# A change to a kernel

A Trainium2 kernel in raw Bass. Each change is traced through the code before it is run; then its result is given, and at the end why.

## The inputs

From the reference program:

~~~python
kernel_name = 'mk_rec_standalone_d1_rec_r8_cf6735'
_drawn_inputs = setup_inputs
def setup_inputs(seed: int=0):
    np.random.seed(seed)
    _w = jnp.asarray
    def _rec_inputs():
        import jax
        import jax.numpy as jnp
        _rk = jax.random.key(seed)
        r_sparse_embed = -0.000928989 + 1.00043 * jax.random.normal(jax.random.fold_in(_rk, 1), (512, 32, 16), jnp.float32)
        return r_sparse_embed
    r_sparse_embed = _rec_inputs()
    def _L0_rec_setup():
        import jax, jax.numpy as jnp
        import numpy as np
        NUM_FIELD = 32
        EMBED_DIM = 16
        BATCH = 256
        def _cin(x0, conv_params, split_flags):
            B, _, D = x0.shape
            x = x0
            results = []
            for (W, b), split in zip(conv_params, split_flags):
                h = x.shape[1]
                z = jnp.einsum('bhd,bmd->bhmd', x, x0).reshape(B, h * x0.shape[1], D)
                xk = jax.nn.relu(jnp.einsum('oc,bcd->bod', W, z) + b[None, :, None])
                if split:
                    half = xk.shape[1] // 2
                    x, xk = (xk[:, :half], xk[:, half:])
                else:
                    x = xk
                results.append(xk)
            return jnp.sum(jnp.concatenate(results, axis=1), axis=2)
        key = jax.random.key(seed)
        ks = jax.random.split(key, 6)
        def xavier(k, shape):
            fan_in, fan_out = (shape[1], shape[0])
            lim = np.sqrt(6.0 / (fan_in + fan_out))
            return jax.random.uniform(k, shape, jnp.float32, -lim, lim)
        sparse_embed = jax.random.normal(ks[0], (BATCH, NUM_FIELD, EMBED_DIM), jnp.float32)
        W1 = xavier(ks[1], (128, NUM_FIELD * 32))
        W2 = xavier(ks[2], (128, NUM_FIELD * 64))
        W3 = xavier(ks[3], (128, NUM_FIELD * 64))
        Wo = jax.random.normal(ks[4], (1, 256), jnp.float32) * np.sqrt(2.0 / (256 + 1))
        return {'sparse_embed': sparse_embed, 'W1': W1, 'b1': jnp.zeros((128,), jnp.float32), 'W2': W2, 'b2': jnp.zeros((128,), jnp.float32), 'W3': W3, 'b3': jnp.zeros((128,), jnp.float32), 'Wo': Wo, 'bo': jnp.zeros((1,), jnp.float32)}
    _L0_rec_all = _L0_rec_setup()
    _L0_rec_in = {k: v for k, v in _L0_rec_all.items() if k in ('W1', 'b1', 'W2', 'b2', 'W3', 'b3', 'Wo', 'bo')}
    del _L0_rec_all
    return {'r_sparse_embed': r_sparse_embed, 'L0_rec_W1': _L0_rec_in['W1'], 'L0_rec_b1': _L0_rec_in['b1'], 'L0_rec_W2': _L0_rec_in['W2'], 'L0_rec_b2': _L0_rec_in['b2'], 'L0_rec_W3': _L0_rec_in['W3'], 'L0_rec_b3': _L0_rec_in['b3'], 'L0_rec_Wo': _L0_rec_in['Wo'], 'L0_rec_bo': _L0_rec_in['bo']}
def setup_inputs(seed=0):
    import zlib
    import numpy as np
    out = dict(_drawn_inputs(seed))
    spreads = {'L0_rec_b1': (0.0, 0.1), 'L0_rec_b2': (0.0, 0.1), 'L0_rec_b3': (0.0, 0.1)}
    factors = {}
    for name, (base, spread) in spreads.items():
        noise = np.random.default_rng([zlib.crc32(name.encode()), seed]).standard_normal(out[name].shape)
        drawn = base * np.exp(spread * noise) if base else spread * noise
        out[name] = jnp.asarray(drawn.astype(out[name].dtype))
    for name, factor in factors.items():
        out[name] = (out[name] * factor).astype(out[name].dtype)
    return out
~~~

## The kernel

This version passes the check below. Parts that the changes do not touch are left out, as marked.

~~~python
from contextlib import ExitStack
import concourse.bass as bass
from concourse import mybir
F32 = mybir.dt.float32
F32R = mybir.dt.float32r
ALU = mybir.AluOpType
ACT = mybir.ActivationFunctionType
AX_X = mybir.AxisListType.X
P = 128
Q = 32
D = 16
BATCH = 512
N = BATCH * D
CH = 512
NCHUNK = N // CH
SAMPLES = CH // D
EARLY = BATCH - SAMPLES
HALF = 64
X_HALF = {1: slice(0, HALF), 2: slice(HALF, P)}
RESULTS = {1: slice(HALF, P), 2: slice(0, HALF), 3: slice(0, P)}
GT = 4
RING = 3
SPLIT = {1: (2,), 2: (3, 3, 3, 3), 3: (3, 3, 3, 3)}
BY_DVE = {1: (1,), 2: (1, 0, 1, 0), 3: (1, 0, 1, 0)}
ZX_BANK = {0: 1, 1: 0, 3: 1, 5: 0, 7: 1}
X_TILE = {1: 2, 2: 3, 3: 3}
POOL_TILE = {1: 3, 2: 1, 3: 1}
QUARTER = {1: 1, 2: 0, 3: 0}
ROWS = 2 * Q
PARTS = 3
ZT = 4
GROUPS = {layer: len(s) for layer, s in SPLIT.items()}
PER_ITER = sum(GROUPS.values())
DVE_PER_ITER = sum(n for by_dve in BY_DVE.values() for n in by_dve)
FIRST = {1: 0, 2: GROUPS[1], 3: GROUPS[1] + GROUPS[2]}
NATIVE_GROUPS = 3
NATIVE_CUT = 2
BSLOTS = 3
XSLOTS = 2
NAT1 = GT - SPLIT[1][0]
XT = GT + 2
XQ = GT
XREP = GT + 1
LOOP = (4, NCHUNK - 2)
LAYERS = {1: (2, 1, 3), 2: (3, 1, 2)}
W_PARTS = {1: (0,), 2: (1, 0), 3: (0, 1)}
def tile_places(layer):
    native = [(g, t) for g, s in enumerate(SPLIT[layer]) for t in range(GT - s)]
    split = [(g, t) for g, s in enumerate(SPLIT[layer]) for t in range(GT - s, GT)]
    return native, split
def split_part(layer, part):
    if layer == 1:
        return slice(0, sum(SPLIT[1]))
    middle = sum(SPLIT[layer][:GROUPS[layer] // 2])
    return (slice(0, middle), slice(middle, sum(SPLIT[layer])))[part]
def layers_of(i):
    return [layer for layer in in_order(i) if exists(i - layer + 1)]
def in_order(i):
    return LAYERS.get(i, (1, 2, 3)) if isinstance(i, int) else (1, 2, 3)
def positions(i):
    return [FIRST[layer] + g for layer in in_order(i) for g in range(GROUPS[layer])]
def groups_before(i):
    if isinstance(i, int) and (i < 2 or i > NCHUNK):
        return sum(GROUPS[layer] for k in range(i) for layer in layers_of(k))
    return i * PER_ITER + (sum(GROUPS[layer] for k in range(2) for layer in layers_of(k)) - 2 * PER_ITER)
def dve_tiles_before(i):
    if isinstance(i, int) and (i < 2 or i > NCHUNK):
        return sum(by_dve for k in range(i) for *_, by_dve in dve_tiles(k))
    return i * DVE_PER_ITER + (sum(by_dve for k in range(2) for *_, by_dve in dve_tiles(k)) - 2 * DVE_PER_ITER)
def dve_tiles(i):
    order = [(layer, g) for layer in layers_of(i) for g in range(GROUPS[layer])]
    return [(layer, g, 0 if is_native(groups_before(i) + k) else BY_DVE[layer][g])
            for k, (layer, g) in enumerate(order)]
def groups_through(layer, c):
    i = c + layer - 1
    if isinstance(i, int):
        here = layers_of(i)
        return groups_before(i) + sum(GROUPS[k] for k in here[:here.index(layer) + 1])
    return groups_before(i) + FIRST[layer] + GROUPS[layer]
def is_native(q):
    return isinstance(q, int) and q < NATIVE_GROUPS
def i_is(i, number):
    return isinstance(i, int) and i == number
def exists(chunk):
    return not isinstance(chunk, int) or 0 <= chunk < NCHUNK
def steps(i):
    found, q, e = [], groups_before(i), dve_tiles_before(i)
    for layer, g, by_dve in dve_tiles(i):
        found.append((FIRST[layer] + g, layer, g, q + len(found), e))
        e = e + by_dve
    return found
def parts_of(layer, g):
    by_dve = BY_DVE[layer][g]
    return GT - SPLIT[layer][g], GT + QUARTER[layer] - by_dve, by_dve
def slot_of(i, k):
    return (groups_before(i) + k) % RING if isinstance(i, int) else k % RING
assert groups_before(2) % RING == 0 and PER_ITER % RING == 0
def iterate(engine, body, last):
    for i in range(LOOP[0]):
        body(i)
    with engine.Fori(LOOP[0], LOOP[1]) as i:
        body(i)
    for i in range(LOOP[1], last + 1):
        body(i)
def cin_kernel(nc, xt, w1, w2, w3, cols, bo, out):
    with ExitStack() as ctx:
        def sb(name, shape, dt=F32):
            return ctx.enter_context(nc.sbuf_tensor(name, shape, dt))
        def sem(name):
            return ctx.enter_context(nc.semaphore(name))
# ... lines 111 to 119 left out
        cols_sb = sb("cols_sb", [P, 5])
        bo_sb = sb("bo_sb", [1, 1])
# ... lines 122 to 126 left out
        x_out = {layer: sb(f"x{layer}_sb", [P, CH]) for layer in (1, 2)}
        results12 = sb("results12", [P, CH])
        results3 = sb("results3", [P, CH])
        a_rep = {2: sb("a2_rep", [P, 2, CH]), 3: sb("a3_rep", [P, 2, CH])}
        z_fifth = results3
        pooled12 = sb("pooled12", [P, BATCH + SAMPLES])
        pooled3 = sb("pooled3", [P, BATCH])
        terms = sb("terms", [P, EARLY])
        ones = sb("ones", [P, 1])
        out_sb = sb("out_sb", [1, BATCH])
        def psum(name, shape):
            return ctx.enter_context(nc.psum_tensor(name, shape, F32))
        x_ps = psum("x_ps", [P, CH])
        a_ps = psum("a_ps", [P, 2, CH])
        zx_ps = psum("zx_ps", [P, 2, CH])
        y_ps = {layer: psum(f"y{layer}_ps", [P, CH]) for layer in (1, 2, 3)}
# ... lines 143 to 147 left out
        bo_loaded = sem("bo_loaded")
        w1_summed = sem("w1_summed")
        w1_rest_summed = sem("w1_rest_summed")
        w_rounded = {layer: sem(f"w{layer}_rounded") for layer in (1, 2, 3)}
        w_split = {layer: sem(f"w{layer}_split") for layer in (1, 2, 3)}
        wq_rounded = sem("wq_rounded")
        wq_made = sem("wq_made")
        x0_loaded = sem("x0_loaded")
        x_loaded = sem("x_loaded")
        b0_loaded = (sem("b0_loaded"), sem("b0_rest_loaded"))
        b_loaded = sem("b_loaded")
        x_in_psum = sem("x_in_psum")
        a_spread = {2: (sem("a2_0_spread"), sem("a2_1_spread")),
                    3: (sem("a3_0_spread"), sem("a3_1_spread"))}
        a_in_psum = {2: (sem("a2_0_in_psum"), sem("a2_1_in_psum")),
                     3: (sem("a3_0_in_psum"), sem("a3_1_in_psum"))}
        z_native_ready = sem("z_native_ready")
# ... lines 165 to 171 left out
        group_used = sem("group_used")
        x_ready = {layer: sem(f"x{layer}_ready") for layer in (1, 2)}
        results_ready = {layer: sem(f"results{layer}_ready") for layer in (1, 2, 3)}
        pooled12_done = sem("pooled12_done")
        pooled3_done = sem("pooled3_done")
        ones_set = sem("ones_set")
        terms_made = sem("terms_made")
        last_begun = sem("last_begun")
        out_summed = sem("out_summed")
        out_ready = sem("out_ready")
        out_stored = sem("out_stored")
        LAST = (NCHUNK - 1) * ROWS * CH
        X_DMAS, B_DMAS, A_DMAS = 8, 4, (2, 3)
        def bank(layer, c):
            return y_ps[2] if layer == 3 and i_is(c, NCHUNK - 1) else y_ps[layer]
        block = ctx.enter_context(nc.Block())
        @block.sync
        def _(sp):
            def rows_of(c, first, partitions, tiles):
                run = bass.AP(xt.tensor, first * CH, partitions + tiles[:-1] + [[1, LAST + tiles[-1][1]]])
                n = bass.ds(c * (ROWS * CH), tiles[-1][1])
                return run[:, n] if len(tiles) == 1 else run[:, :, n]
            def load_x(c):
                if not isinstance(c, int) or c > 1:
                    sp.wait_ge(x_loaded, (c - 1) * (16 * X_DMAS))
                place = (c % XSLOTS) * (XT * CH)
                loaded = x0_loaded if i_is(c, 0) else x_loaded
                for r in range(P // Q):
                    rows = slice(Q * r, Q * r + Q)
                    sp.dma_start(shifted[rows, bass.ds(place, GT * CH)],
                                 rows_of(c, GT * r, [[CH, Q]], [[1, GT * CH]])).then_inc(loaded, 16)
                    sp.dma_start(shifted[rows, bass.ds(place + XQ * CH, 2 * CH)].rearrange("p (t n) -> p t n", t=2),
                                 rows_of(c, Q // 2, [[CH, Q]], [[Q // 2 * CH, 2], [1, CH]])).then_inc(loaded, 16)
            def load_b(c, parts=None):
                if not isinstance(c, int) or c > 1:
                    sp.wait_ge(b_loaded, (c - 1) * (16 * B_DMAS))
                if not isinstance(c, int) or c >= BSLOTS:
                    sp.wait_ge(z_native_ready, groups_before(c))
                for j, end, loaded in parts or ((0, 8, b_loaded),):
                    size = (end - j) * CH
                    dst = b_fac[:, bass.ds((c % BSLOTS) * (8 * CH) + j * CH, size)]
                    for m in range(4):
                        sp.dma_start(dst[Q * m:Q * m + Q], rows_of(c, 8 * m + j, [[0, Q]], [[1, size]])
                                     ).then_inc(loaded, 16)
            def spread(layer, c):
                sp.wait_ge(x_ready[layer], c + 1)
                top = X_HALF[layer].start
                for k, to, rows, count in ((0, 0, 0, 2), (0, 2, 0, 2), (1, 1, 0, 2), (1, 3, 0, 1), (1, 0, 1, 1)):
                    sp.dma_start(a_rep[layer + 1][Q * to:Q * (to + count), k, :],
                                 x_out[layer][top + Q * rows:top + Q * (rows + count), :]
                                 ).then_inc(a_spread[layer + 1][k], 16)
            def load_w(layer, w, part):
                middle = nat[layer] + split_part(layer, 0).stop
                tiles = slice(0, middle) if part == 0 else slice(middle, GT * GROUPS[layer])
                sp.dma_start(w_raw[layer][:, tiles, :], w[:, tiles, :]).then_inc(w_loaded[layer][part], 16)
            load_x(0)
            sp.dma_start(w1_sb[:, 0:2 * NAT1], w1[:, 0:2 * NAT1]).then_inc(w1_loaded, 16)
            sp.dma_start(w1_sb[:, 2 * NAT1:], w1[:, 2 * NAT1:]).then_inc(w1_rest_loaded, 16)
            sp.dma_start(cols_sb[:], cols).then_inc(cols_loaded, 16)
            load_w(2, w2, 0)
            load_b(0, ((0, 4, b0_loaded[0]),))
            def body(i):
                if i_is(i, 0):
                    spread(1, 0)
                    load_b(0, ((4, 8, b0_loaded[1]),))
                    load_w(2, w2, 1)
                    load_x(1)
                    load_w(3, w3, 0)
                    return
                if i_is(i, 1):
                    spread(2, 0)
                    load_w(3, w3, 1)
                    load_x(2)
                    spread(1, 1)
                    load_b(1)
                    sp.dma_start(bo_sb[:], bo).then_inc(bo_loaded, 16)
                    load_x(3)
                    return
                if exists(i):
                    spread(1, i)
                if i_is(i, 2):
                    load_b(2)
                if exists(i + 2):
                    load_x(i + 2)
                if exists(i - 1):
                    spread(2, i - 1)
                if exists(i + 1):
                    load_b(i + 1)
            iterate(sp, body, NCHUNK)
            sp.wait_ge(out_ready, 2)
            sp.dma_start(out.rearrange("b o -> o b"), out_sb[:]).then_inc(out_stored, 16)
            sp.wait_ge(out_stored, 16)
        @block.scalar
        def _(act):
            def x_to_psum(c):
                act.wait_ge(x_loaded, c * (16 * X_DMAS))
                nc.scalar.activation(x_ps[:], shifted[:, bass.ds((c % XSLOTS) * (XT * CH) + XREP * CH, CH)], ACT.Copy
                                     ).then_inc(x_in_psum, 1)
            def a_to_psum(layer, half, c):
                act.wait_ge(a_spread[layer][half], (c + 1) * (16 * A_DMAS[half]))
                nc.scalar.activation(a_ps[:, half, :], a_rep[layer][:, half, :], ACT.Copy
                                     ).then_inc(a_in_psum[layer][half], 1)
            def y_to_sbuf(layer, c):
                act.wait_ge(group_used, groups_through(layer, c))
                if i_is(c, 0) and layer == 1:
                    act.wait_ge(cols_loaded, 16)
                if layer < 3:
                    x = X_HALF[layer]
                    nc.scalar.activation(x_out[layer][x, :], bank(layer, c)[x, :], ACT.Relu,
                                         bias=cols_sb[x, layer - 1:layer]).then_inc(x_ready[layer], 1)
                results, rows = (results12, results12, results3)[layer - 1], RESULTS[layer]
                if layer == 2:
                    act.wait_ge(pooled12_done, c + 1)
                elif not isinstance(c, int) or c > 0:
                    act.wait_ge(pooled12_done if layer == 1 else pooled3_done, c)
                nc.scalar.activation(results[rows, :], bank(layer, c)[rows, :], ACT.Relu,
                                     bias=cols_sb[rows, layer - 1:layer]).then_inc(results_ready[layer], 1)
            def round_w(layer, part):
                if layer > 1:
                    act.wait_ge(w_loaded[layer][part], 16)
                tiles = split_part(layer, part)
                nc.scalar.activation(wh[layer][:, tiles, :], w_raw[layer][:, nat[layer]:, :][:, tiles, :], ACT.Copy
                                     ).then_inc(w_rounded[layer], 1)
            act.wait_ge(w1_rest_summed, 1)
            nc.scalar.activation(wq[:], wq_raw, ACT.Copy).then_inc(wq_rounded, 1)
            round_w(1, 0)
            def body(i):
                here = {step[0]: (step, k) for k, step in enumerate(steps(i))}
                for pos in positions(i):
                    if pos in here and not is_native(here[pos][0][3]):
                        (pos, layer, g, q, e), k = here[pos]
                        slot, (native, end, by_dve) = slot_of(i, k), parts_of(layer, g)
                        act.wait_ge(z_ready, q + 1)
                        nc.scalar.activation(zh[:, slot, 0:end - native, :], z[:, slot, native:end, :], ACT.Copy
                                             ).then_inc(zh_ready, 1)
                        if by_dve:
                            act.wait_ge(zx_ready, e + 1)
                            nc.scalar.activation(zh[:, slot, end - native, :], zx_ps[:, ZX_BANK[pos], :], ACT.Copy
                                                 ).then_inc(zxh_ready, 1)
                    if i_is(i, 0):
                        if pos == 0:
                            y_to_sbuf(1, 0)
                        continue
                    if i_is(i, 1):
                        if pos == 2:
                            a_to_psum(2, 1, 0)
                            round_w(2, 1)
                        if pos == 4:
                            round_w(2, 0)
                            x_to_psum(1)
                            y_to_sbuf(2, 0)
                        if pos == 0:
                            y_to_sbuf(1, 1)
                            round_w(3, 0)
                            a_to_psum(3, 0, 0)
                            a_to_psum(3, 1, 0)
                        continue
                    if i_is(i, 2):
                        if pos == 5:
                            round_w(3, 1)
                        if pos == 7:
                            a_to_psum(2, 0, 1)
                            x_to_psum(2)
                        if pos == 0:
                            a_to_psum(2, 1, 1)
                        if pos == 2:
                            y_to_sbuf(1, 2)
                        if pos == 4:
                            a_to_psum(2, 0, 2)
                            x_to_psum(3)
                        continue
                    if pos == 0 and i_is(i, NCHUNK):
                        act.wait_ge(z_native_ready, groups_before(i))
                    if pos == 0 and exists(i - 1):
                        a_to_psum(2, 1, i - 1)
# ... lines 347 to 364 left out
        def _(pool):
            nc.gpsimd.memset(ones[:], 1.0).then_inc(ones_set, 1)
            pool.wait_ge(w1_rest_loaded, 16)
            nc.gpsimd.tensor_tensor(w_raw[1][:, NAT1:, :], w1_sb[:, 2 * NAT1:GT + NAT1, :],
                                    w1_sb[:, GT + NAT1:2 * GT, :], ALU.add).then_inc(w1_rest_summed, 1)
            def body(i):
                for k, (pos, layer, g, q, e) in enumerate(steps(i)):
                    if is_native(q):
                        continue
                    slot, (native, end, by_dve) = slot_of(i, k), parts_of(layer, g)
                    pool.wait_ge(zh_ready, q - NATIVE_GROUPS + 1)
                    nc.gpsimd.tensor_tensor(zl[:, slot, 0:end - native, :], z[:, slot, native:end, :],
                                            zh[:, slot, 0:end - native, :].bitcast(F32), ALU.subtract
                                            ).then_inc(zl_ready, 1)
            iterate(pool, body, NCHUNK + 1)
        @block.vector
        def _(dve):
            def split_w(layer, part):
                dve.wait_ge(w_rounded[layer], W_PARTS[layer].index(part) + 1)
                tiles = split_part(layer, part)
                nc.vector.tensor_tensor(wl[layer][:, tiles, :], w_raw[layer][:, nat[layer]:, :][:, tiles, :],
                                        wh[layer][:, tiles, :].bitcast(F32), ALU.subtract).then_inc(w_split[layer], 1)
            def pool_dims(results, pooled, rows, block):
                return nc.vector.tensor_reduce(pooled[rows, bass.ds(block * SAMPLES, SAMPLES)],
                                               results[rows, :].rearrange("p (b d) -> p b d", d=D),
                                               AX_X, ALU.add)
            def pool12(i):
                if exists(i):
                    dve.wait_ge(results_ready[1], i + 1)
                if exists(i - 1):
                    dve.wait_ge(results_ready[2], i)
                rows = RESULTS[1] if i_is(i, 0) else RESULTS[2] if i_is(i, NCHUNK) else slice(0, P)
                pool_dims(results12, pooled12, rows, i).then_inc(pooled12_done, 1)
            def early_samples():
                dve.wait_ge(cols_loaded, 16)
                dve.wait_ge(pooled3_done, NCHUNK - 1)
                nc.vector.tensor_scalar(terms[:], pooled3[:, 0:EARLY], cols_sb[:, 4:5], None, ALU.mult
                                        ).then_inc(terms_made, 1)
                dve.wait_ge(pooled12_done, NCHUNK + 1)
                dve.wait_ge(terms_made, 1)
                for rows, first in ((RESULTS[1], 0), (RESULTS[2], SAMPLES)):
                    nc.vector.scalar_tensor_tensor(terms[rows, :], pooled12[rows, first:first + EARLY],
                                                   cols_sb[rows, 3:4], terms[rows, :], ALU.mult, ALU.add
                                                   ).then_inc(terms_made, 1)
                dve.wait_ge(out_summed, 1)
                dve.wait_ge(bo_loaded, 16)
                nc.vector.tensor_scalar(out_sb[:, 0:EARLY], y_ps[1][0:1, 0:EARLY], bo_sb[0:1, 0:1], None, ALU.add
                                        ).then_inc(out_ready, 1)
            def pool3(c):
                dve.wait_ge(results_ready[3], c + 1)
                pool_dims(results3, pooled3, RESULTS[3], c).then_inc(pooled3_done, 1)
            def multiply(dst, factor, others):
                return nc.vector.tensor_tensor(dst, factor.unsqueeze(1).to_broadcast(list(dst.shape)), others,
                                               ALU.mult)
            def product(i, step, k):
                pos, layer, g, q, e = step
                c, slot, (native, end, by_dve) = i - (layer - 1), slot_of(i, k), parts_of(layer, g)
                if layer == 1:
                    others = shifted[:, bass.ds((c % XSLOTS) * (XT * CH), XT * CH)
                                     ].rearrange("p (t n) -> p t n", t=XT)
                    if is_native(q):
                        factor = others[:, XREP, :]
                        dve.wait_ge(x0_loaded, 16 * X_DMAS)
                    else:
                        factor = x_ps[:]
                        dve.wait_ge(x_in_psum, c)
                        dve.wait_ge(x_loaded, c * (16 * X_DMAS))
                else:
                    half, j = divmod(g, GROUPS[layer] // 2)
                    others = b_fac[:, bass.ds((c % BSLOTS) * (8 * CH) + GT * j * CH, GT * CH)
                                   ].rearrange("p (j n) -> p j n", j=GT)
                    if layer == 2 and i_is(c, 0):
                        dve.wait_ge(b0_loaded[j], 16 * B_DMAS)
                    elif layer == 2 and g == 0:
                        dve.wait_ge(b_loaded, c * (16 * B_DMAS))
                    if is_native(q):
                        factor = a_rep[layer][:, half, :]
                        dve.wait_ge(a_spread[layer][half], 16 * A_DMAS[half])
                    else:
                        factor = a_ps[:, half, :]
                        dve.wait_ge(a_in_psum[layer][half], c if layer == 2 and half == 0 else c + 1)
                if not isinstance(q, int) or q >= RING:
                    dve.wait_ge(group_used, q - (RING - 1))
                if is_native(q):
                    multiply(z[:, slot, 0:NATIVE_CUT, :], factor, others[:, 0:NATIVE_CUT, :]
                             ).then_inc(z_native_ready, 1)
                    if i_is(i, 0):
                        dve.wait_ge(w1_loaded, 16)
                        nc.vector.tensor_tensor(w_raw[1][:, 0:NAT1, :], w1_sb[:, 0:NAT1, :],
                                                w1_sb[:, NAT1:2 * NAT1, :], ALU.add).then_inc(w1_summed, 1)
                    multiply(z[:, slot, NATIVE_CUT:, :], factor, others[:, NATIVE_CUT:GT, :]).then_inc(z_ready, 1)
                    if layer == 1:
                        multiply(z_fifth[:].unsqueeze(1), factor, others[:, XQ:XQ + 1, :]).then_inc(z_fifth_ready, 1)
                    return
                pool = POOL_TILE[layer] if by_dve else native
                multiply(z[:, slot, native:end, :], factor, others[:, pool:pool + end - native, :]).then_inc(z_ready, 1)
                if by_dve:
                    done = e - 1 if pos == 1 else e
                    if not isinstance(e, int) or done > 0:
                        dve.wait_ge(zxl_ready, done)
                    bank = ZX_BANK[pos]
                    multiply(zx_ps[:, bank:bank + 1, :], factor, others[:, X_TILE[layer]:X_TILE[layer] + 1, :]
                             ).then_inc(zx_ready, 1)
                multiply(z[:, slot, 0:native, :], factor, others[:, 0:native, :]).then_inc(z_native_ready, 1)
            def subtract(i, step, k):
                pos, layer, g, q, e = step
                slot, (native, end, by_dve) = slot_of(i, k), parts_of(layer, g)
                dve.wait_ge(zxh_ready, e + 1)
                nc.vector.tensor_tensor(zl[:, slot, end - native, :], zx_ps[:, ZX_BANK[pos], :],
                                        zh[:, slot, end - native, :].bitcast(F32), ALU.subtract
                                        ).then_inc(zxl_ready, 1)
            def body(i):
                here = {s[0]: (s, k) for k, s in enumerate(steps(i))}
                before = None
                for pos in positions(i):
                    if pos in here:
                        product(i, *here[pos])
                    if before in here and before in ZX_BANK and not is_native(here[before][0][3]):
                        subtract(i, *here[before])
                    before = pos
                    if i_is(i, 0):
                        if pos == 0:
                            dve.wait_ge(wq_rounded, 1)
                            nc.vector.tensor_tensor(wq[Q:2 * Q, 0, :], wq_raw[Q:2 * Q, 0, :],
                                                    wq[Q:2 * Q, 0, :].bitcast(F32), ALU.subtract).then_inc(wq_made, 1)
                            split_w(1, 0)
                        continue
                    if i_is(i, 1):
                        if pos == 2:
                            pool12(0)
                            split_w(2, 1)
                        if pos == 0:
                            subtract(i, *here[0])
                            split_w(2, 0)
                            split_w(3, 0)
                            break
                        continue
                    if i_is(i, 2):
                        if pos == 5:
                            split_w(3, 1)
                        if pos == 8:
                            pool12(1)
                        continue
                    if pos == (4 if i_is(i, 3) else 1) and exists(i - 2):
                        pool12(i - 1)
                    if pos == (7 if i_is(i, NCHUNK + 1) else 5) and exists(i - 3):
                        pool3(i - 3)
                    if pos == 8 and i_is(i, NCHUNK + 1):
                        early_samples()
            iterate(dve, body, NCHUNK + 2)
            dve.wait_ge(out_summed, 2)
            nc.vector.tensor_scalar(out_sb[:, EARLY:], y_ps[3][0:1, 0:SAMPLES], bo_sb[0:1, 0:1], None, ALU.add
                                    ).then_inc(out_ready, 1)
        @block.tensor
        def _(pe):
            def dot(column, rows, part, first, start=False, stop=False):
                return nc.tensor.matmul(y_ps[3][0:1, 0:SAMPLES], cols_sb[rows, column:column + 1],
                                        part[rows, first:first + SAMPLES], start=start, stop=stop)
            def body(i):
                for k, (pos, layer, g, q, e) in enumerate(steps(i)):
                    if i_is(i, NCHUNK + 1) and g == GROUPS[3] - 1:
                        pe.wait_ge(ones_set, 1)
                        pe.wait_ge(terms_made, 3)
                        nc.tensor.matmul(y_ps[1][0:1, 0:EARLY], ones[:], terms[:], start=True, stop=True
                                         ).then_inc(out_summed, 1)
                        pe.wait_ge(pooled12_done, NCHUNK + 1)
                        pe.wait_ge(results_ready[3], NCHUNK - 1)
                        dot(3, RESULTS[1], pooled12, EARLY, start=True).then_inc(last_begun, 1)
                        pe.wait_ge(last_begun, 1)
                        dot(3, RESULTS[2], pooled12, EARLY + SAMPLES)
                    c, slot, (native, end, by_dve) = i - (layer - 1), slot_of(i, k), parts_of(layer, g)
                    y = bank(layer, c)[:]
                    if g == 0 and layer == 3 and i_is(c, NCHUNK - 1):
                        pe.wait_ge(results_ready[2], NCHUNK)
                    elif g == 0 and (not isinstance(c, int) or c > 0):
                        pe.wait_ge(results_ready[layer], c)
                    natives, splits = tile_places(layer)
                    if is_native(q):
                        if layer == 1:
                            pe.wait_ge(w1_summed, 1)
                        else:
                            pe.wait_ge(w_loaded[layer][0], 16)
                        pe.wait_ge(z_native_ready, q + 1)
                        for t in range(GT):
                            if t == NATIVE_CUT:
                                if layer == 1:
                                    pe.wait_ge(w1_rest_summed, 1)
                                pe.wait_ge(z_ready, q + 1)
                            weights = w_raw[layer][:, (natives + splits).index((g, t)), :]
                            mm = nc.tensor.matmul(y, weights, z[:, slot, t, :], start=(g == 0 and t == 0), stop=False)
                        if layer == 1:
                            pe.wait_ge(z_fifth_ready, c + 1)
                            mm = nc.tensor.matmul(y, wq_raw[:, 1, :], z_fifth[:], start=False, stop=True)
                        mm.then_inc(group_used, 1)
                        continue
                    if i_is(i, 1) and layer == 1:
                        pe.wait_ge(w_split[1], 1)
                        pe.wait_ge(wq_made, 1)
                    if layer == 2 and (i_is(i, 1) and g == 2 or i_is(i, 2) and g == 0):
                        pe.wait_ge(w_split[2], i)
                    if layer == 3 and i_is(i, 2) and g in (0, 2):
                        pe.wait_ge(w_split[3], g // 2 + 1)
                    by_pool = end - native - QUARTER[layer]
                    pool = POOL_TILE[layer] if by_dve else native
                    places = [(t, splits.index((g, pool + t))) for t in range(by_pool)]
                    x_part = end - native
                    x_weights = splits.index((g, X_TILE[layer])) if by_dve else None
                    pe.wait_ge(zh_ready, q - NATIVE_GROUPS + 1)
                    for t, w in places:
                        nc.tensor.matmul(y, wh[layer][:, w, :], zh[:, slot, t, :],
# ... lines 575 to 578 left out
                    if by_dve:
                        pe.wait_ge(zxh_ready, e + 1)
                        for weights in (wh, wl):
                            nc.tensor.matmul(y, weights[layer][:, x_weights, :], zh[:, slot, x_part, :],
                                             start=False, stop=False)
                    pe.wait_ge(z_native_ready, q + 1)
                    for t in range(native):
                        nc.tensor.matmul(y, w_raw[layer][:, natives.index((g, t)), :], z[:, slot, t, :],
                                         start=False, stop=False)
                    last = g == GROUPS[layer] - 1
                    pe.wait_ge(zl_ready, q - NATIVE_GROUPS + 1)
                    for t, w in places:
                        end_here = last and not by_dve and not QUARTER[layer] and t == by_pool - 1
                        mm = nc.tensor.matmul(y, wh[layer][:, w, :], zl[:, slot, t, :], start=False, stop=end_here)
                    if layer == 1:
                        mm = nc.tensor.matmul(y, wq[:, 1, :], zl[:, slot, by_pool, :], start=False,
                                              stop=(last and not by_dve))
                    if by_dve:
                        pe.wait_ge(zxl_ready, e + 1)
                        mm = nc.tensor.matmul(y, wh[layer][:, x_weights, :], zl[:, slot, x_part, :],
                                              start=False, stop=last)
                    mm.then_inc(group_used, 1)
            iterate(pe, body, NCHUNK + 1)
            pe.wait_ge(pooled3_done, NCHUNK)
            dot(4, RESULTS[3], pooled3, EARLY, stop=True).then_inc(out_summed, 1)
def tiles_on_host(w, layer):
    native, split = tile_places(layer)
    return w[:, [g * GT + t for g, t in native + split], :]
def kernel(r_sparse_embed, L0_rec_W1, L0_rec_b1, L0_rec_W2, L0_rec_b2, L0_rec_W3, L0_rec_b3,
           L0_rec_Wo, L0_rec_bo):
# ... lines 609 to 619 left out
    w1q = np.stack([np.tile(W1[:, k, (k + Q // 2) % Q].T, (4, 1))] * 2, axis=1)
    w1b[:Q, 0], w1q[2 * Q:, 0], w1q[Q:, 1] = 0, 0, 0
    def blocks(W, layer):
        w = np.asarray(W).reshape(P, 2, Q, 4, 8).transpose(3, 2, 1, 4, 0)
        w = np.stack([w[m][:, ::-1] if m % 2 else w[m] for m in range(4)])
        return tiles_on_host(w.reshape(P, 16, P), layer)
# ... lines 626 to 636 left out
    args = [nc.dram_tensor(n, a.shape, F32, kind="ExternalInput").ap() for n, a in arrays.items()]
    args.append(nc.dram_tensor("out_dram", (BATCH, 1), F32, kind="ExternalOutput").ap())
# ... lines 639 to 641 left out
~~~

## The check

Each version is built for the chip and then run in the instruction-level simulator with its race detector on. The run must end, and the outputs must be finite and agree with the reference within bounds. A version can fail by a data race, a semaphore race, a deadlock, NaN or inf, wrong values, a read of memory that it has not written, or a refusal by the build. The simulator fills memory that was never written with NaN and refuses most reads of bytes that still belong to an earlier tile. The race detector takes semaphore waits and drains, with what follows from them, as order. Queue order serves between TensorE's matmuls and transposes, except in the row-tile case below; on another engine it does not order a compute instruction's write after an earlier compute instruction's read, whatever the distance. It also counts as data races, when nothing orders them, two engines on one PSUM bank and 32-partition quadrant, reads included; two matmuls from different row tiles of one tiling mode into one bank and quadrant; and two Pool instructions in which different Q7 cores both read or both write the same 16 partitions, the cores being counted from each operand's start partition. A wait on an engine's compute instruction covers its earlier compute instructions. Most reads of SBUF or PSUM bytes last written under another tensor's name are refused, padding included.

## Change 1, to the kernel above

~~~diff
--- before.py
+++ after.py
@@ -43,6 +43,8 @@
 XREP = GT + 1
 LOOP = (4, NCHUNK - 2)
 LAYERS = {1: (2, 1, 3), 2: (3, 1, 2)}
+DIRECT = {2: 2, 3: 1}
+HALVED = 3
 W_PARTS = {1: (0,), 2: (1, 0), 3: (0, 1)}
 def tile_places(layer):
     native = [(g, t) for g, s in enumerate(SPLIT[layer]) for t in range(GT - s)]
@@ -154,7 +156,7 @@
         wq_made = sem("wq_made")
         x0_loaded = sem("x0_loaded")
         x_loaded = sem("x_loaded")
-        b0_loaded = (sem("b0_loaded"), sem("b0_rest_loaded"))
+        b_half_loaded = [(sem(f"b{c}_loaded"), sem(f"b{c}_rest_loaded")) for c in range(HALVED)]
         b_loaded = sem("b_loaded")
         x_in_psum = sem("x_in_psum")
         a_spread = {2: (sem("a2_0_spread"), sem("a2_1_spread")),
@@ -203,8 +205,8 @@
                     sp.dma_start(shifted[rows, bass.ds(place + XQ * CH, 2 * CH)].rearrange("p (t n) -> p t n", t=2),
                                  rows_of(c, Q // 2, [[CH, Q]], [[Q // 2 * CH, 2], [1, CH]])).then_inc(loaded, 16)
             def load_b(c, parts=None):
-                if not isinstance(c, int) or c > 1:
-                    sp.wait_ge(b_loaded, (c - 1) * (16 * B_DMAS))
+                if not isinstance(c, int) or c > HALVED:
+                    sp.wait_ge(b_loaded, (c - HALVED) * (16 * B_DMAS))
                 if not isinstance(c, int) or c >= BSLOTS:
                     sp.wait_ge(z_native_ready, groups_before(c))
                 for j, end, loaded in parts or ((0, 8, b_loaded),):
@@ -224,33 +226,34 @@
                 middle = nat[layer] + split_part(layer, 0).stop
                 tiles = slice(0, middle) if part == 0 else slice(middle, GT * GROUPS[layer])
                 sp.dma_start(w_raw[layer][:, tiles, :], w[:, tiles, :]).then_inc(w_loaded[layer][part], 16)
+            def load_b_half(c, j):
+                load_b(c, ((4 * j, 4 * j + 4, b_half_loaded[c][j]),))
             load_x(0)
             sp.dma_start(w1_sb[:, 0:2 * NAT1], w1[:, 0:2 * NAT1]).then_inc(w1_loaded, 16)
             sp.dma_start(w1_sb[:, 2 * NAT1:], w1[:, 2 * NAT1:]).then_inc(w1_rest_loaded, 16)
             sp.dma_start(cols_sb[:], cols).then_inc(cols_loaded, 16)
             load_w(2, w2, 0)
-            load_b(0, ((0, 4, b0_loaded[0]),))
+            load_b_half(0, 0)
+            load_b_half(0, 1)
+            load_w(2, w2, 1)
+            load_x(1)
+            load_w(3, w3, 0)
+            load_w(3, w3, 1)
+            sp.wait_ge(x_ready[1], 1)
+            load_x(2)
+            load_b_half(1, 0)
+            load_b_half(1, 1)
+            sp.wait_ge(x_ready[1], 2)
+            load_x(3)
+            sp.dma_start(bo_sb[:], bo).then_inc(bo_loaded, 16)
             def body(i):
-                if i_is(i, 0):
-                    spread(1, 0)
-                    load_b(0, ((4, 8, b0_loaded[1]),))
-                    load_w(2, w2, 1)
-                    load_x(1)
-                    load_w(3, w3, 0)
-                    return
-                if i_is(i, 1):
-                    spread(2, 0)
-                    load_w(3, w3, 1)
-                    load_x(2)
-                    spread(1, 1)
-                    load_b(1)
-                    sp.dma_start(bo_sb[:], bo).then_inc(bo_loaded, 16)
-                    load_x(3)
+                if i_is(i, 0) or i_is(i, 1):
                     return
                 if exists(i):
                     spread(1, i)
                 if i_is(i, 2):
-                    load_b(2)
+                    load_b_half(2, 0)
+                    load_b_half(2, 1)
                 if exists(i + 2):
                     load_x(i + 2)
                 if exists(i - 1):
@@ -268,17 +271,29 @@
                 nc.scalar.activation(x_ps[:], shifted[:, bass.ds((c % XSLOTS) * (XT * CH) + XREP * CH, CH)], ACT.Copy
                                      ).then_inc(x_in_psum, 1)
             def a_to_psum(layer, half, c):
-                act.wait_ge(a_spread[layer][half], (c + 1) * (16 * A_DMAS[half]))
+                if isinstance(c, int) and c < DIRECT[layer]:
+                    act.wait_ge(x_ready[layer - 1], c + 1)
+                    top = X_HALF[layer - 1].start
+                    size = (HALF, Q)[half]
+                    for to, row in (((0, 0), (HALF, 0)), ((Q, 0), (2 * Q, Q), (3 * Q, 0), (0, Q)))[half]:
+                        copy = nc.scalar.activation(a_ps[to:to + size, half, :],
+                                                    x_out[layer - 1][top + row:top + row + size, :], ACT.Copy)
+                    copy.then_inc(a_in_psum[layer][half], 1)
+                    return
+                act.wait_ge(a_spread[layer][half], (c + 1 - DIRECT[layer]) * (16 * A_DMAS[half]))
                 nc.scalar.activation(a_ps[:, half, :], a_rep[layer][:, half, :], ACT.Copy
                                      ).then_inc(a_in_psum[layer][half], 1)
-            def y_to_sbuf(layer, c):
+            def x_to_sbuf(layer, c):
                 act.wait_ge(group_used, groups_through(layer, c))
                 if i_is(c, 0) and layer == 1:
                     act.wait_ge(cols_loaded, 16)
-                if layer < 3:
-                    x = X_HALF[layer]
-                    nc.scalar.activation(x_out[layer][x, :], bank(layer, c)[x, :], ACT.Relu,
-                                         bias=cols_sb[x, layer - 1:layer]).then_inc(x_ready[layer], 1)
+                x = X_HALF[layer]
+                if isinstance(c, int) and 0 < c <= DIRECT[layer + 1]:
+                    for half in range(2):
+                        act.wait_ge(a_in_psum[layer + 1][half], c)
+                nc.scalar.activation(x_out[layer][x, :], bank(layer, c)[x, :], ACT.Relu,
+                                     bias=cols_sb[x, layer - 1:layer]).then_inc(x_ready[layer], 1)
+            def results_to_sbuf(layer, c):
                 results, rows = (results12, results12, results3)[layer - 1], RESULTS[layer]
                 if layer == 2:
                     act.wait_ge(pooled12_done, c + 1)
@@ -286,6 +301,12 @@
                     act.wait_ge(pooled12_done if layer == 1 else pooled3_done, c)
                 nc.scalar.activation(results[rows, :], bank(layer, c)[rows, :], ACT.Relu,
                                      bias=cols_sb[rows, layer - 1:layer]).then_inc(results_ready[layer], 1)
+            def y_to_sbuf(layer, c):
+                if layer < 3:
+                    x_to_sbuf(layer, c)
+                else:
+                    act.wait_ge(group_used, groups_through(layer, c))
+                results_to_sbuf(layer, c)
             def round_w(layer, part):
                 if layer > 1:
                     act.wait_ge(w_loaded[layer][part], 16)
@@ -310,25 +331,29 @@
                                                  ).then_inc(zxh_ready, 1)
                     if i_is(i, 0):
                         if pos == 0:
-                            y_to_sbuf(1, 0)
+                            x_to_sbuf(1, 0)
+                            a_to_psum(2, 0, 0)
+                            results_to_sbuf(1, 0)
+                            a_to_psum(2, 1, 0)
                         continue
                     if i_is(i, 1):
                         if pos == 2:
-                            a_to_psum(2, 1, 0)
                             round_w(2, 1)
                         if pos == 4:
                             round_w(2, 0)
                             x_to_psum(1)
-                            y_to_sbuf(2, 0)
+                            x_to_sbuf(2, 0)
+                            a_to_psum(3, 0, 0)
                         if pos == 0:
-                            y_to_sbuf(1, 1)
                             round_w(3, 0)
-                            a_to_psum(3, 0, 0)
-                            a_to_psum(3, 1, 0)
                         continue
                     if i_is(i, 2):
                         if pos == 5:
+                            a_to_psum(3, 1, 0)
+                        if pos == 6:
                             round_w(3, 1)
+                            results_to_sbuf(2, 0)
+                            y_to_sbuf(1, 1)
                         if pos == 7:
                             a_to_psum(2, 0, 1)
                             x_to_psum(2)
@@ -406,10 +431,6 @@
                     nc.vector.scalar_tensor_tensor(terms[rows, :], pooled12[rows, first:first + EARLY],
                                                    cols_sb[rows, 3:4], terms[rows, :], ALU.mult, ALU.add
                                                    ).then_inc(terms_made, 1)
-                dve.wait_ge(out_summed, 1)
-                dve.wait_ge(bo_loaded, 16)
-                nc.vector.tensor_scalar(out_sb[:, 0:EARLY], y_ps[1][0:1, 0:EARLY], bo_sb[0:1, 0:1], None, ALU.add
-                                        ).then_inc(out_ready, 1)
             def pool3(c):
                 dve.wait_ge(results_ready[3], c + 1)
                 pool_dims(results3, pooled3, RESULTS[3], c).then_inc(pooled3_done, 1)
@@ -433,16 +454,12 @@
                     half, j = divmod(g, GROUPS[layer] // 2)
                     others = b_fac[:, bass.ds((c % BSLOTS) * (8 * CH) + GT * j * CH, GT * CH)
                                    ].rearrange("p (j n) -> p j n", j=GT)
-                    if layer == 2 and i_is(c, 0):
-                        dve.wait_ge(b0_loaded[j], 16 * B_DMAS)
+                    if layer == 2 and isinstance(c, int) and c < HALVED:
+                        dve.wait_ge(b_half_loaded[c][j], 16 * B_DMAS)
                     elif layer == 2 and g == 0:
-                        dve.wait_ge(b_loaded, c * (16 * B_DMAS))
-                    if is_native(q):
-                        factor = a_rep[layer][:, half, :]
-                        dve.wait_ge(a_spread[layer][half], 16 * A_DMAS[half])
-                    else:
-                        factor = a_ps[:, half, :]
-                        dve.wait_ge(a_in_psum[layer][half], c if layer == 2 and half == 0 else c + 1)
+                        dve.wait_ge(b_loaded, (c - HALVED + 1) * (16 * B_DMAS))
+                    factor = a_ps[:, half, :]
+                    dve.wait_ge(a_in_psum[layer][half], c + 1)
                 if not isinstance(q, int) or q >= RING:
                     dve.wait_ge(group_used, q - (RING - 1))
                 if is_native(q):
@@ -459,7 +476,7 @@
                 pool = POOL_TILE[layer] if by_dve else native
                 multiply(z[:, slot, native:end, :], factor, others[:, pool:pool + end - native, :]).then_inc(z_ready, 1)
                 if by_dve:
-                    done = e - 1 if pos == 1 else e
+                    done = e - 1 if pos == 1 or pos == 5 and i_is(i, 2) else e
                     if not isinstance(e, int) or done > 0:
                         dve.wait_ge(zxl_ready, done)
                     bank = ZX_BANK[pos]
@@ -492,15 +509,19 @@
                     if i_is(i, 1):
                         if pos == 2:
                             pool12(0)
+                        if pos == 3:
                             split_w(2, 1)
+                        if pos == 4:
+                            split_w(2, 0)
                         if pos == 0:
-                            subtract(i, *here[0])
-                            split_w(2, 0)
-                            split_w(3, 0)
                             break
                         continue
                     if i_is(i, 2):
                         if pos == 5:
+                            step = [(s, k) for k, s in enumerate(steps(1)) if s[0] == 0]
+                            subtract(1, *step[0])
+                            split_w(3, 0)
+                        if pos == 7:
                             split_w(3, 1)
                         if pos == 8:
                             pool12(1)
@@ -512,6 +533,10 @@
                     if pos == 8 and i_is(i, NCHUNK + 1):
                         early_samples()
             iterate(dve, body, NCHUNK + 2)
+            dve.wait_ge(out_summed, 1)
+            dve.wait_ge(bo_loaded, 16)
+            nc.vector.tensor_scalar(out_sb[:, 0:EARLY], y_ps[1][0:1, 0:EARLY], bo_sb[0:1, 0:1], None, ALU.add
+                                    ).then_inc(out_ready, 1)
             dve.wait_ge(out_summed, 2)
             nc.vector.tensor_scalar(out_sb[:, EARLY:], y_ps[3][0:1, 0:SAMPLES], bo_sb[0:1, 0:1], None, ALU.add
                                     ).then_inc(out_ready, 1)
@@ -522,16 +547,6 @@
                                         part[rows, first:first + SAMPLES], start=start, stop=stop)
             def body(i):
                 for k, (pos, layer, g, q, e) in enumerate(steps(i)):
-                    if i_is(i, NCHUNK + 1) and g == GROUPS[3] - 1:
-                        pe.wait_ge(ones_set, 1)
-                        pe.wait_ge(terms_made, 3)
-                        nc.tensor.matmul(y_ps[1][0:1, 0:EARLY], ones[:], terms[:], start=True, stop=True
-                                         ).then_inc(out_summed, 1)
-                        pe.wait_ge(pooled12_done, NCHUNK + 1)
-                        pe.wait_ge(results_ready[3], NCHUNK - 1)
-                        dot(3, RESULTS[1], pooled12, EARLY, start=True).then_inc(last_begun, 1)
-                        pe.wait_ge(last_begun, 1)
-                        dot(3, RESULTS[2], pooled12, EARLY + SAMPLES)
                     c, slot, (native, end, by_dve) = i - (layer - 1), slot_of(i, k), parts_of(layer, g)
                     y = bank(layer, c)[:]
                     if g == 0 and layer == 3 and i_is(c, NCHUNK - 1):
@@ -599,6 +614,14 @@
                                               start=False, stop=last)
                     mm.then_inc(group_used, 1)
             iterate(pe, body, NCHUNK + 1)
+            pe.wait_ge(pooled12_done, NCHUNK + 1)
+            pe.wait_ge(results_ready[3], NCHUNK - 1)
+            dot(3, RESULTS[1], pooled12, EARLY, start=True).then_inc(last_begun, 1)
+            pe.wait_ge(ones_set, 1)
+            pe.wait_ge(terms_made, 3)
+            nc.tensor.matmul(y_ps[1][0:1, 0:EARLY], ones[:], terms[:], start=True, stop=True).then_inc(out_summed, 1)
+            pe.wait_ge(last_begun, 1)
+            dot(3, RESULTS[2], pooled12, EARLY + SAMPLES)
             pe.wait_ge(pooled3_done, NCHUNK)
             dot(4, RESULTS[3], pooled3, EARLY, stop=True).then_inc(out_summed, 1)
 def tiles_on_host(w, layer):
~~~

### Trace

**1. Hunks in order.**
- Constants `DIRECT = {2: 2, 3: 1}` and `HALVED = 3`.
- `b0_loaded` becomes `b_half_loaded[c][j]` for c in 0..2.
- `load_b` waits `b_loaded` only for c > 3, at `(c - 3) * 64`.
- The SP prologue is hoisted. `spread(1,0)`, `spread(2,0)` and `spread(1,1)` go. Waits on `x_ready[1]` at 1 and 2 stand before `load_x(2)` and `load_x(3)`.
- `a_to_psum` copies `x_out` directly into `a_ps` for early chunks, and the `a_spread` counts shift.
- `y_to_sbuf` splits into `x_to_sbuf` and `results_to_sbuf`. ACT iterations 0 to 2 are reordered.
- The DVE early `out_sb` add moves to the tail.
- For layers 2 and 3 `product` always reads `a_ps`. `done` is lowered for pos 5 of i=2.
- The DVE `split_w` and `subtract` calls move.
- The PE output matmuls move after the loop.

**2. Group numbering.** GROUPS is 1, 4, 4 and FIRST is 0, 1, 5.
- i=0: pos 0, q0 (native).
- i=1, order (2,1,3): pos 1..4 are q1, q2 (native), q3, q4; pos 0 is q5 (layer 1, chunk 1).
- i=2, order (3,1,2): pos 5..8 are q6..q9 (layer 3, chunk 0); pos 0 is q10; pos 1..4 are q11..q14.
- The DVE tile index e is: q3 e0, q5 e1, q6 e2, q8 e3, q10 e4.
- `groups_through(1,1)` = 6 and `groups_through(2,0)` = 5.

**3. Semaphore counts.**
- `b_loaded` is first incremented by `load_b(3)`. DVE needs `(3-3+1)*64` = 64 for c=3, which matches. `load_b(4)` waits 64, so only one load is in flight on it.
- `a_spread[2]` starts with `spread(1,2)`, and ACT needs `(2+1-2)` units for c=2. `a_spread[3]` starts with `spread(2,1)`, and c=1 needs `(1+1-1)` units. Both agree.
- `a_in_psum[2][0]` now gains chunk 0, so `c + 1` is right for every half.
- `w_rounded[2]` order is part 1, then part 0, matching `W_PARTS[2]`.

**4. Is the direct copy legal and complete?**
- Half 0 copies 64 partitions to `a_ps[0:64]` and `[64:128]`, from top 0 (layer 2) or top 64 (layer 3).
- Half 1 copies 32 partitions to 32, 64, 96 and 0, from rows 0, Q, 0, Q. The old spread gave 32..95 rows 0..63, 96 rows 0..31, and 0 rows 32..63, which is identical.
- The writes are fp32 into PSUM, at quadrant starts. The passing `activation` lines already use 64-partition operands; on differing input and output start partitions for ACT the Trainium skill does not say.
- The increment on the last copy covers the earlier ones, and `act.wait_ge(x_ready[layer - 1], c + 1)` orders the read after the write.

**5. Can `a_ps` be overwritten while DVE reads it?**
- `a_to_psum(3,0,0)` follows `x_to_sbuf(2,0)`, which waits `group_used` 5. PE q4 waited `z_native_ready` 5, so all DVE reads of q1..q4 are complete.
- `a_to_psum(3,1,0)` writes half 1 under the same cover, while DVE reads half 0, another bank.
- `a_to_psum(2,0,1)` at pos 7 follows `z_ready` 9, which covers q6 and q7 entirely, since q8's first multiply comes later on DVE.
- `a_to_psum(2,1,1)` at pos 0 follows `z_ready` 11, which covers q8 and q9. This place is closed.

**6. The `x_out` write-after-read on ACT.**
- `x_to_sbuf(1,1)` waits both `a_in_psum[2]` at 1.
- `x_to_sbuf(1,2)` waits them at 2, issued at pos 7 and pos 0, before pos 2.
- `x_to_sbuf(2,1)` waits `a_in_psum[3]` at 1. Each direct reader is covered.

**7. Deadlock check, iterations 1 and 2.**
- PE q3 needs `w_split[2]` 1. DVE gives it at pos 3, after product q3, from ACT's `round_w(2,1)` at pos 2, which has no compute dependency.
- PE q5 needs `zxl_ready` 2, now from `subtract(1, ...)` after DVE product q6.
- Product q6 needs `a_in_psum[3][0]` (ACT i=1 pos 4, `group_used` 5), `group_used` 4, and `zxl_ready` `done` = e-1 = 1. None needs PE q5. It writes zx bank 0, while q5's tile sits in bank 1.
- The deferred subtract needs `zxh_ready` 2, which ACT issues at i=1 pos 0.
- ACT i=2 pos 6 needs `z_ready` 8 (DVE q7: `group_used` 5), `pooled12_done` 1 (DVE i=1 pos 2) and `group_used` 6, all reachable.
- DVE q8 needs `group_used` 6, `a_in_psum[3][1]` and `zxl_ready` 3; the subtract of q6 follows product q7.
- PE q8 needs `w_split[3]` 2, which DVE gives at pos 7 after ACT's pos 6 rounding.
- `pool12(1)` at pos 8 needs `results_ready` 2 and 1, both from ACT pos 6.
- SP stalls at `x_ready[1]` 2 until ACT i=2 pos 6. Chunk 2's x and chunk 1's b are issued earlier. No cycle forms.

**8. PSUM banks under the new order.**
- zx bank 0: e0 used `ZX_BANK[3]` = 1, so q6's write to bank 0 is its first use.
- The deferred subtract reads bank 1 after ACT's copy (`zxh_ready` 2). q8 rewrites bank 1 after `zxl_ready` 3.
- ACT's copy of bank 0 (e2) may overlap the deferred subtract on bank 1, a different bank.
- `results_to_sbuf(2,0)` lost its own `group_used` wait, but `x_to_sbuf(2,0)` waited 5 earlier on ACT. PE q11 waits `results_ready[2]` 1 before restarting the bank.
- `results_to_sbuf(1,0)` precedes PE q5 through `results_ready[1]` 1.
- `x_to_psum(2)` at pos 7 follows `z_ready` 9, covering q5's reads of `x_ps`.

**9. Slots of `shifted` and `b_fac`.**
- `load_x(2)` overwrites slot 0 after `x_ready[1]` 1, which follows `group_used` 1 and `z_fifth_ready`.
- `load_x(3)` overwrites slot 1 after `x_ready[1]` 2, which follows `group_used` 6 and ACT's `x_to_psum(1)`.
- `load_x(2)` waits `x_loaded` 128 and `load_x(3)` waits 256, as before.
- `load_b(3)` overwrites b slot 0 after `z_native_ready` 15, past q9.
- Layer 3 reads of b halves are covered by DVE's earlier layer 2 waits.
- `spread(1,2)` and `spread(2,1)` are now the first writes of `a_rep`, and their readers wait `a_spread`.

**10. `results12`.** ACT now writes rows 0..63 (2,0) and then rows 64..127 (1,1). The second waits `pooled12_done` 1, after `pool12(0)` read those rows. `z_fifth` aliases `results3` and is untouched.

**11. The tail.**
- The first `dot` writes `y_ps[3]` after `results_ready[3]` 15. The last layer 3 chunk uses `y_ps[2]`.
- The ones matmul sits between two row-tile dots, but targets `y_ps[1]`. The second dot waits `last_begun`.
- `terms_made` 3 comes from `early_samples` at i=17 pos 8, which no longer waits on PE. It needs `pooled3_done` 15 (pos 7) and `pooled12_done` 17.
- `y_ps[1]` is free: `pooled12_done` 17 implies `results_ready[1]` 16.
- `out_summed` is incremented by PE alone, in matmul order, so the waits at 1 and 2 are unambiguous.
- `pool3(15)` runs at i=18, before DVE's tail waits, so PE's `pooled3_done` 16 is met.
- Does DVE's read of `y_ps[1]` collide with `dot(4)`? That writes `y_ps[3]`, another bank.
- `dot(4)` now follows the second dot closely, with only `pooled3_done` between them. It is a 128-row matmul against a 64-row one, a different tiling mode, so the row-tile rule does not apply and TensorE queue order serves.

**12. Left out.** The rest of ACT's `body` for i ≥ 3 and part of PE's body are not printed.

**13. Weighing.** No printed line gives a race, a cycle or a miscount. The riskiest new access is the deferred `subtract(1, *step[0])` on zx bank 1, closed by `dve.wait_ge(zxh_ready, e + 1)` and by q8's `zxl_ready` wait at 3. The forecast is a pass, with the partition-shifted ACT copies as the remaining doubt.

Verdict before the run: it passes the check (chance of passing: 77 in 100).

### Result

The version passed the check. It also gave the right result on a Trainium2 chip.

## Why change 1 passed

A near version failed with a data race:

~~~text
RaceCondition: Single-core race (core 0)
WRITE(x1_sb) without proper synchronization with prior op READ(x1_sb) which is Activation instruction #44, but this WRITE is only synchronized with Activation instructions through #41.
Prior Instruction I-449 : ACT Activation out=[dt.float32@a_ps_set+98816:[[1024, 32], [1, 512]]] in=[dt.float32@x1_sb_set:[[512, 32], [1, 512]], 0, 1, 0] func=ActivationFunctionType.Copy 
Current Instruction I-458 : ACT Activation wait:S[group_used]>=11 out=[dt.float32@x1_sb_set:[[512, 64], [1, 512]]] in=[dt.float32@y1_ps_set:[[512, 64], [1, 512]], dt.float32@cols_sb_set:[[5, 64], [1, 1]], 1, 0] func=ActivationFunctionType.Relu  update:S[x1_ready]++1
~~~

From that version to this one:

~~~diff
--- before.py
+++ after.py
@@ -289,4 +289,7 @@
                     act.wait_ge(cols_loaded, 16)
                 x = X_HALF[layer]
+                if isinstance(c, int) and 0 < c <= DIRECT[layer + 1]:
+                    for half in range(2):
+                        act.wait_ge(a_in_psum[layer + 1][half], c)
                 nc.scalar.activation(x_out[layer][x, :], bank(layer, c)[x, :], ACT.Relu,
                                      bias=cols_sb[x, layer - 1:layer]).then_inc(x_ready[layer], 1)
~~~

The place most exposed is `x_out[layer]`. In the kernel before the change only SP's `spread` DMAs read it. Change 1 adds ScalarE readers for early chunks: the direct branch of `a_to_psum` copies `x_out[layer - 1][top + row:top + row + size, :]` into `a_ps`. The next chunk's `x_to_sbuf` then rewrites those rows on the same engine.

The rule comes from the check's description: outside TensorE, queue order does not order a compute instruction's write after an earlier compute instruction's read, whatever the distance. The line that keeps it right is `act.wait_ge(a_in_psum[layer + 1][half], c)` under `0 < c <= DIRECT[layer + 1]`. It applies to layer 1 chunks 1 and 2 and to layer 2 chunk 1. The increment sits on the last copy of each half, and a wait on it covers the earlier copies.

The near version lacks those three lines. In its message the write I-458 waits `group_used` >= 11, which is `groups_through(1,2)`: q6..q9 are layer 3 and q10 is layer 1, so this is `x_to_sbuf(1, 2)`. The read I-449 is a 32-partition Copy from `x1_sb` into `a_ps`, likely a half-1 copy of `a_to_psum(2, 1, 1)`. That copy is issued after q10's tile, so `group_used` 11 does not cover it. The near version on the chip: not run.

The trace in hindsight. The forecast was right. Step 6 decided it: it listed the `a_in_psum` waits before each `x_out` rewrite, the lines the near version lacks. Step 13 ranked the deferred `subtract` as riskiest; the near run points to `x_out` instead.

Step 8's "q6's write to bank 0 is its first use" holds: e0 is q3 at pos 3 of i=1, with `ZX_BANK[3]` = 1, and q1 (pos 1, bank 0) is native and writes no `zx_ps` tile. 

Step 6's `x_to_sbuf(2,1)` and steps 3 and 9 for later chunks rest on the left-out part of ACT's `body`. The doubt in steps 4 and 13 on partition-shifted ScalarE copies is settled by the build and the chip run.

To carry over. When a change replaces a DMA reader of an SBUF buffer with copies on the engine that also rewrites it, check that a wait or an explicit drain orders each later rewrite after the last of those copies. The waits already on the write may come from work issued before the copies.
